# Forward pass of a four-stage graph neural network over batched node features

A Trainium2 kernel in raw Bass, and a series of changes to it. Each change is traced through the code, then its result is given.

The first `nc.Block()` loads weights and adjacency and builds masks, counts, ranks and split high/low operands on all five engines, ordered by the `made`, `loaded` and `adj_loaded` semaphores and by the counts that `link` raises. The second Block lets each engine run `walk`, which goes through its own list from `TURNS`: sixteen groups of two graphs over six buffer slots, plus one preparation group named by `PREP`. PSUM is four tensors of 1024 fp32 columns, two banks each. Tiles in PSUM are handed over by the `full` and `taken` counts, and SBUF results by the per-slot `sig` counts. The edge preparation is handed over by the `edge` counts, and writes of the first Block reach the second across the Block's end, where the engines meet.

## The inputs

The reference program's inputs, by name, type and shape:

~~~text
x: float32 [32, 512, 128]
adj: float32 [512, 512]
L0_gnn_others_weight: float32 [128, 128]
L0_gnn_self_weight: float32 [128, 128]
L0_gnn_att_weight: float32 [256, 1]
L1_gnn_Wp: float32 [128, 128]
L1_gnn_bp: float32 [128]
L1_gnn_a_src: float32 [128]
L1_gnn_a_dst: float32 [128]
L1_gnn_gat_g: float32 [128]
L1_gnn_gat_b: float32 [128]
L1_gnn_eps: float32 [1]
L1_gnn_W1: float32 [128, 128]
L1_gnn_b1: float32 [128]
L1_gnn_mlp_g: float32 [128]
L1_gnn_mlp_b: float32 [128]
L1_gnn_W2: float32 [128, 128]
L1_gnn_b2: float32 [128]
L2_gnn_W: float32 [128, 128]
L2_gnn_a: float32 [256, 1]
L2_gnn_bias: float32 [128]
L3_gnn_W: float32 [2, 128, 128]
L3_gnn_e: float32 [1, 256]
L3_gnn_bias: float32 [128]
~~~

## The kernel

This version passes the check below. Parts that the changes do not touch are left out, as marked.

~~~python
from contextlib import ExitStack
import concourse.bass as bass
from concourse import mybir
P = 128
ALU = mybir.AluOpType
ACT = mybir.ActivationFunctionType
F32 = mybir.dt.float32
F32R = mybir.dt.float32r
I32 = mybir.dt.int32
AX_X = mybir.AxisListType.X
NS = 6
G = 2
BANKS = 8
RING = 2
LN_EPS = 1e-5
NEG = -9000000000000000.0
TINY = 1e-30
STEPS = [
    ("load", 0, "sp"),
    ("stat0", 0, "dve pool"),
    ("scale0", 0, "act"),
    ("norm0", 2, "pe act"),
# ... lines 23 to 70 left out
    ("shift3", 0, "pool"),
    ("feat3", 4, "pe act dve"),
    ("agg3", 2, "pe dve"),
    ("store", 0, "sp"),
]
PREP = [
    ("eoffm", 1, "pe"),
    ("eedge", 4, "pe act"),
    ("eat", 0, "dve"),
    ("ecover", 4, "pe dve"),
    ("evalue", 4, "pe dve"),
    ("emask", 0, "dve"),
    ("esoft", 0, "act dve"),
    ("eturn", 4, "pe act dve"),
]
TURNS = {
# ... lines 87 to 90 left out
           "cfdaafffdffdfcfccceccdecddcfdfeddedffbdeeefefeffebeecffdcffbdcedfefef"),
    "act": ("g0110g2021g01244303011200341105501103015142021303221023021351033012001014114250542403105245402215314"
           "512243563222446372573644622372343473346443688668747668537537655638847748854788599755596aa9686a659798"
           "76699a76956765957997776a87ab866b6788baa77878baaa889ab9b8caac9bbd98ada8cbb898d9cab99a9adaabeeccc9cbed"
           "dcabe9cddbbce9ded9bcbeebbbcdfecfaedfacfcbdedaffdfdfcceffcdcecdeffecfdfdedffbbeedffeeefffbcdcedfcdefe"
           "fef"),
    "dve": ("102gggg1010g0g02041311200011122345040321103304110415203522013133554220223313300452411345550001012002"
           "4140011451514125530422304516154223722422626276676334466527376732334348347644386778664843886747857886"
           "736585783884987455799a9595956a99a98566a55799a99a6866775966a596aa77b667787767ab7ab988a6abbbc7ba8bb8aa"
           "7988bdab8cb8b889d9caabdcc8d9dc89bca9eacd9cad9aa9becca9ddce9ceeebddceeeddbabd9cae9ecbebfebdcffbffdbbf"
           "befccffadeaffffddebcfcccefcfcdcdfdededffcddeedffeebeeffeffefcfddcbefef"),
    "pool": ("01201043120153240135234010521430510021421562374626234736847783865384547989a596a96755a679ab67687b87bc"
           "ab98da89c8adbcae9cdde9ebc9ebdabfcfafefdcdfcebfdefcdbecfdefef"),
    "sp": ("403510617228394a5b6c7d8e9fadcbef"),
}
HOMES = ("0123456701234567012347056123412341235641702356415670415067125304304356717204356072071241207431256074"
         "3612543612354072361546150723461341634613461507234615072346150723461613450726712345016273473273250164"
# ... lines 108 to 114 left out
def bcast(ap, n):
    return ap.unsqueeze(2).to_broadcast([ap.shape[0], ap.shape[1], n])
def wide(ap):
    return ap.to_broadcast([ap.shape[0], P])
def repeat(ap, n):
    return ap.unsqueeze(1).to_broadcast([ap.shape[0], n, ap.shape[1]])
def gnn_kernel(nc, x, adj, Wo_d, Ws_d, att0_d, Wp_d, bp_d, asrc_d, adst_d, gatg_d, gatb_d, eps_d, W1_d, b1_d,
               mlpg_d, mlpb_d, W2_d, b2_d, Wq_d, att2_d, bias2_d, W3_d, e_d, bias3_d, out):
    B, N, F = x.shape
    T = N // P
    TG = T * G
    HALF = T // 2
    WD = F + 2
    GROUPS = B // G
    NE = e_d.shape[1]
    MB = NE // P
    assert F == P and G == 2 and T == 4 and B % G == 0 and TG * F == 1024
    ctx = ExitStack()
    with ctx:
        def sb(name, shape, dt=F32, stack=ctx):
            return stack.enter_context(nc.sbuf_tensor(name, shape, dt))
        def sem(name):
            return ctx.enter_context(nc.semaphore(name))
        ps = [ctx.enter_context(nc.psum_tensor(f"ps{i}", [P, 1024], F32)) for i in range(4)]
# ... lines 139 to 162 left out
        X = [sb(f"X{s}", [P, TG, F]) for s in range(NS // 2)]
# ... lines 164 to 167 left out
        loaded = {n: sem("loaded_" + n) for n in ("weights", "vectors", "rest")}
        adj_loaded = sem("adj_loaded")
        POOL_SETUP = 14
        POOL_IDENT = 10
        made = {n: sem("made_" + n) for n in (
            "pool", "adjn", "maskT", "turn", "WT_ps", "WT", "rowtot", "bprep", "wvec", "gin_hi", "counts",
            "off", "off_b", "off_col", "rowtot_b", "rank")}
        edge = {n: sem("edge_" + n) for n in ("rows", "at", "masked", "exp", "soft", "hi", "done")}
        dve_order = sem("dve_order")
        act_order = sem("act_order")
        pool_order = sem("pool_order")
        order = {}
        for e, turns in TURNS.items():
# ... lines 181 to 195 left out
            def __init__(self, name, group):
                self.name, self.group = name, group
                self.s, self.g = group % NS, group // NS
            def all_groups(self, per_group, n):
                return self.group * per_group + n
            def tile(self, name, n=0):
                return self.tile_of(name, self.group, n)
            def tile_of(self, name, group, n=0):
                return tile_at[name, group, n]
            def matrix(self, name):
                m = mat_at[name, self.group]
                before = mat_of[m - RING] if m >= RING else None
                return m % RING, m // RING, before
        def walk(e, run):
            for g, name in order[e]:
                u = Step(name, g)
                run[name](u, u.s)
        def count(it, per_group, n):
            return it * per_group + (n + 1)
# ... lines 215 to 223 left out
        Y, LOW, HE, LOWB, HT, HI, ST, US, CD, CF, CE, CS, MX, SM, DS, HS, SR = ([] for _ in range(17))
        def slot_first(s):
            with ExitStack() as sc:
                Y.append(sb(f"Y{s}", [P, TG, WD], F32, sc))
            LOW.append(sb(f"LOW{s}", [P, TG, WD], F32R))
            ST.append(sb(f"ST{s}", [P, TG, 6]))
            SM.append(sb(f"SM{s}", [P, 13, TG]))
# ... lines 231 to 268 left out
        HIB = sb("HIB", [P, TG, F], F32R)
        PT = [sb(f"PT{r}", [P, T, N]) for r in range(RING)]
# ... lines 271 to 307 left out
        VA = [he[:, :, 0:F] for he in HE]
        YF = [y[:, :, 0:F] for y in Y]
        LO = [low[:, :, 0:F] for low in LOW]
        LOB = [low[:, :, 0:F] for low in LOWB]
        S_SUM, S_DIF, S_Q, S_DD, S_VAR, S_MEAN, S_RSTD, S_INV, S_RS, S_A, S_B, S_Z, S_SHIFT = range(13)
        LNS = ["norm0", "norm1", "gat1", "mlpb1", "norm2", "norm3"]
        NLN = len(LNS)
        ln_at = {n: k for k, n in enumerate(LNS)}
        NORMED = ["norm0", "norm1", "gat1", "mlpb1", "norm2", "norm3"]
        nd_at = {n: k for k, n in enumerate(NORMED)}
        ATT = {"1": 0, "2": 1}
        HIS = {"a0": 0, "b0": 1, "1": 2, "3a": 3, "3b": 4, "3c": 5, "3d": 6}
        LOS = {"0": 0, "1": 1, "3": 2}
        def rows_of(ap, u, b):
            return ap.rearrange("b (t p) f -> b p t f", p=P)[u.all_groups(G, b)]
        def column(v):
            return v.rearrange("(p o) -> p o", o=1)
        WEIGHTS = [(Wo[:], Wo_d), (feat1w[:, 0:F], Wp_d), (feat2w[:, 0:F], Wq_d),
# ... lines 326 to 328 left out
        VECTORS = [(brow[p0:p0 + 1, k, :], v.partition_broadcast(1)) for p0 in (0, 32)
# ... lines 330 to 332 left out
        REST = [(Ws[:], Ws_d), (W1[:], W1_d), (W2[:], W2_d), (W3[:], W3_d.rearrange("k f g -> f k g")),
# ... lines 334 to 336 left out
        def rstd_of(pool, link, s, inv):
            TT, TS = nc.gpsimd.tensor_tensor, nc.gpsimd.tensor_scalar
# ... lines 339 to 355 left out
        def scaled(dst, src, s, func):
            for n in range(TG):
                a = nc.scalar.activation(dst[:, n, 0:F], src[:, n, 0:F], func, scale=SM[s][:, S_RSTD, n:n + 1],
                                         bias=SM[s][:, S_SHIFT, n:n + 1])
            return a
        with nc.Block() as block:
            @block.sync
            def _(sp):
                for t in range(T):
                    sp.dma_start(adj_raw[:, t, :], adj[t * P:(t + 1) * P, :]).then_inc(adj_loaded, 16)
                for s in range(NS // 2):
                    for b in range(G):
                        sp.dma_start(X[s][:, b::G, :],
                                     x.rearrange("b (t p) f -> b p t f", p=P)[s * G + b]).then_inc(x_loaded[s], 16)
                for dst, src in REST:
                    sp.dma_start(dst, src).then_inc(loaded["rest"], 16)
                for s in taken:
                    sp.sem_inc(s, 1)
                for s in sig["stored"]:
                    sp.sem_inc(s, 16)
                sp.wait_ge(loaded["rest"], 16 * len(REST))
            @block.gpsimd
            def _(pool):
                nc.gpsimd.memset(ident[:], 0.0).then_inc(made["pool"], 1)
                nc.gpsimd.memset(ones[:], 1.0).then_inc(made["pool"], 1)
                nc.gpsimd.memset(work1[:], 1.0).then_inc(made["pool"], 1)
                nc.gpsimd.memset(minus_half[:], -0.5).then_inc(made["pool"], 1)
                nc.gpsimd.memset(ones_r[:].bitcast(F32), 1.0).then_inc(made["pool"], 1)
                for zeros in (pick, bias_p, bias_1, bias_2):
                    nc.gpsimd.memset(zeros[:].bitcast(F32), 0.0).then_inc(made["pool"], 1)
                pool.wait_ge(made["pool"], 9)
                nc.gpsimd.affine_select(out=ident[:], in_=ident[:], compare_op=ALU.not_equal, fill=1.0, base=0,
                                        pattern=[[-1, P]], channel_multiplier=1).then_inc(made["pool"], 1)
                nc.gpsimd.affine_select(out=upper[:], in_=work1[:], compare_op=ALU.is_ge, fill=0.0, base=0,
                                        pattern=[[-P, T], [1, N]], channel_multiplier=-1).then_inc(made["pool"], 1)
                nc.gpsimd.affine_select(out=strict[:], in_=work1[:], compare_op=ALU.is_gt, fill=0.0, base=0,
                                        pattern=[[-P, T], [1, N]], channel_multiplier=-1).then_inc(made["pool"], 1)
                nc.gpsimd.iota(m_int[:], [[1, NE]], base=0, channel_multiplier=0).then_inc(made["pool"], 1)
                nc.gpsimd.iota(mc_int[:], [[P, MB]], base=0, channel_multiplier=1).then_inc(made["pool"], 1)
                order = [0]
                def link(ins):
                    order[0] += 1
                    ins.then_inc(pool_order, 1)
                    pool.wait_ge(pool_order, order[0])
                TT, TS, copy = nc.gpsimd.tensor_tensor, nc.gpsimd.tensor_scalar, nc.gpsimd.tensor_copy
                mT = maskT[:].bitcast(F32)
                pool.wait_ge(loaded["vectors"], 16 * len(VECTORS))
                link(TS(small[:, 0:1], epscol[:], 1.0, None, ALU.add))
                link(TT(epsd[:], ident[:], wide(small[:, 0:1]), ALU.mult))
                pool.wait_ge(made["maskT"], 2)
                for k in range(T):
                    a = TT(diagg[:, k, :], mT[:, k, k * P:(k + 1) * P], epsd[:], ALU.add)
                link(a)
                pool.wait_ge(made["gin_hi"], 1)
                for k in range(T):
                    a = copy(gin_hi[:, k, k * P:(k + 1) * P], diagg[:, k, :])
                link(a)
                for k in range(T):
                    TT(gin_lo[:, k, :], diagg[:, k, :], gin_hi[:, k, k * P:(k + 1) * P].bitcast(F32), ALU.subtract)
                pool.wait_ge(loaded["rest"], 16 * len(REST))
                nc.gpsimd.tensor_scalar(bias3[:], bias3[:], -1.0, None, ALU.add)
                pool.sem_clear(pool_order)
            @block.tensor
            def _(pe):
                T_, MM = nc.tensor.transpose, nc.tensor.matmul
                pe.wait_ge(made["adjn"], 1)
                pe.wait_ge(made["pool"], POOL_IDENT)
                for j in range(T):
                    for i in range(T):
                        o = (j % 2) * N + i * P
                        mm = T_(ps[j // 2][:, o:o + P], adjn[:, i, j * P:(j + 1) * P].bitcast(F32), ident[:])
                    if j % 2 == 1:
                        mm.then_inc(made["turn"], 1)
                pe.wait_ge(loaded["weights"], 16 * len(WEIGHTS))
                for n, w in enumerate((Wo, feat1w, feat2w)):
                    mm = T_(ps[2][:, N + n * P:N + (n + 1) * P], w[:, 0:F], ident[:])
                mm.then_inc(made["WT_ps"], 1)
                pe.wait_ge(made["pool"], POOL_SETUP)
                pe.wait_ge(made["counts"], 1)
                for k in range(T):
                    mm = MM(ps[3][:, N:2 * N], cntrep[:, k, :], strict[:, k, :], start=(k == 0), stop=(k == T - 1))
                mm.then_inc(made["off"], 1)
                pe.wait_ge(made["maskT"], 2)
                for j in range(T):
                    mm = MM(ps[3][:, 0:N], ones_r[:], maskT[:, j, :], start=(j == 0), stop=(j == T - 1))
                mm.then_inc(made["rowtot"], 1)
                pe.wait_ge(made["bprep"], 1)
                pe.wait_ge(made["WT"], 1)
                MM(ps[2][:, 384:386], WoT[:], att0[:], start=True, stop=True)
                MM(ps[2][:, 386:388], WpT[:], asd[:], start=True, stop=True)
                MM(ps[2][:, 388:390], WqT[:], att2[:], start=True, stop=True)
                MM(ps[2][:, 390:391], bprep[:], asum[:], start=True, stop=True).then_inc(made["wvec"], 1)
                pe.wait_ge(made["off_b"], 1)
                for i in range(T):
                    mm = MM(ps[2][:, N + 400 + i:N + 401 + i], off_b[:, i * P:(i + 1) * P], ident[:, 0:1], start=True, stop=True)
                mm.then_inc(made["off_col"], 1)
                for i in range(T):
                    for j in range(T):
                        mm = MM(ps[i // 2][:, (i % 2) * N:(i % 2 + 1) * N], maskT[:, j, i * P:(i + 1) * P],
                                upper[:, j, :], start=(j == 0), stop=(j == T - 1))
                    if i % 2 == 1:
                        mm.then_inc(made["rank"], 1)
            @block.scalar
            def _(act):
                A = nc.scalar.activation
                for dst, src in WEIGHTS:
                    act.dma_start(dst, src).then_inc(loaded["weights"], 16)
                for dst, src in VECTORS:
                    act.dma_start(dst, src).then_inc(loaded["vectors"], 16)
                for h in range(2):
                    act.wait_ge(made["turn"], h + 1)
                    for k in (2 * h, 2 * h + 1):
                        for c in range(2):
                            n = c * (N // 2)
                            o = (k % 2) * N + n
                            a = A(maskT[:, k, n:n + N // 2], ps[h][:, o:o + N // 2], ACT.Copy,
                                  accum_out=cnt_half[:, k, c:c + 1])
                    a.then_inc(made["maskT"], 1)
                act.wait_ge(made["WT_ps"], 1)
                for n, w in enumerate((WoT, WpT, WqT)):
                    a = A(w[:], ps[2][:, N + n * P:N + (n + 1) * P], ACT.Copy)
                a.then_inc(made["WT"], 1)
                act.wait_ge(made["off"], 1)
                A(off_b[:], ps[3][:, N:2 * N], ACT.Copy).then_inc(made["off_b"], 1)
                act.wait_ge(made["maskT"], 2)
                act.wait_ge(made["rowtot"], 1)
                A(rowtot_b[:], ps[3][:, 0:N], ACT.Copy).then_inc(made["rowtot_b"], 1)
                A(gin_hi[:], maskT[:].bitcast(F32), ACT.Copy).then_inc(made["gin_hi"], 1)
                for h in range(2):
                    act.wait_ge(made["rank"], h + 1)
                    A(rank[:, 2 * h:2 * h + 2, :], ps[h][:].rearrange("p (a n) -> p a n", a=2), ACT.Copy)
            @block.vector
            def _(dve):
                V = nc.vector
                order = [0]
                def link(ins):
                    order[0] += 1
                    ins.then_inc(dve_order, 1)
                    dve.wait_ge(dve_order, order[0])
                dve.wait_ge(adj_loaded, 16 * T)
                V.tensor_scalar(adjn[:], adj_raw[:], 0.0, None, ALU.is_gt).then_inc(made["adjn"], 1)
                dve.wait_ge(made["adjn"], 1)
                link(V.reduce_sum(cnt_row[:], adjn[:].bitcast(F32), AX_X))
# ... lines 499 to 502 left out
                a.then_inc(made["counts"], 1)
                dve.wait_ge(loaded["weights"], 16 * len(WEIGHTS))
                V.tensor_tensor(asum[:], asd[:, 0:1], asd[:, 1:2], ALU.add)
                V.tensor_scalar(bprep[:], ones[:], bpcol[:, 0:1], None, ALU.mult).then_inc(made["bprep"], 1)
                V.tensor_copy(adj_top[:], adjn[:, 0:HALF, :].bitcast(F32))
                V.tensor_copy(m_row[:], m_int[:])
                V.tensor_copy(m_col[:], mc_int[:])
                dve.wait_ge(made["maskT"], 2)
                mT = maskT[:].bitcast(F32)
                link(V.tensor_tensor(cnt_all[:], cnt_half[:, :, 0], cnt_half[:, :, 1], ALU.add))
# ... lines 513 to 529 left out
                V.tensor_copy(feat1w[:, F + 1:F + 2], wv[:, 2:3])
                V.tensor_copy(feat2w[:, F:F + 1], wv[:, 5:6])
                V.tensor_copy(feat2w[:, F + 1:F + 2], wv[:, 4:5])
                dve.wait_ge(loaded["vectors"], 16 * len(VECTORS))
                V.tensor_copy(e_hi[:], e_col[:])
                V.tensor_copy(bhi[32:33], brow[32:33])
                link(V.tensor_copy(chi[:], wv[:, 6:7]))
                V.tensor_tensor(e_lo[:], e_col[:], e_hi[:].bitcast(F32), ALU.subtract)
                for p0 in (0, 32):
                    V.tensor_copy(pick[p0:p0 + 1, :], ones[p0:p0 + 1, :])
                for k, bias in enumerate((bias_p, bias_1, bias_2)):
                    V.tensor_copy(bias[0:1, 0:F], brow[0:1, k, :])
                    V.tensor_tensor(bias[32:33, 0:F], brow[32:33, k, :], bhi[32:33, k, :].bitcast(F32), ALU.subtract)
                V.tensor_copy(bias_p[0:1, F + 1:F + 2], wv[0:1, 6:7])
                V.tensor_tensor(bias_p[32:33, F + 1:F + 2], wv[32:33, 6:7], chi[32:33, :].bitcast(F32), ALU.subtract)
                dve.wait_ge(made["off_col"], 1)
                link(V.tensor_copy(off_col[:], ps[2][:, N + 400:N + 400 + T]))
                dve.wait_ge(made["off_b"], 1)
                dve.wait_ge(made["rowtot_b"], 1)
                V.tensor_tensor(end_col[:], off_col[:], cnt_row[:], ALU.add)
                link(V.tensor_tensor(rowtot_b[:], rowtot_b[:], off_b[:], ALU.add))
                for i in range(T):
                    V.tensor_scalar(below[:, i, :], m_row[:], end_col[:, i:i + 1], None, ALU.is_ge)
                for m in range(MB):
                    a = V.tensor_scalar(at[:, m, :], rowtot_b[:], m_col[:, m:m + 1], None, ALU.is_le)
                link(a)
                for i in range(T):
                    V.scalar_tensor_tensor(out=row_ofT[:, i, :], in0=m_row[:], scalar=off_col[:, i:i + 1],
                                           in1=below[:, i, :], op0=ALU.is_ge, op1=ALU.subtract)
                for m in range(MB):
                    a = V.scalar_tensor_tensor(out=row_of[:, m, :], in0=off_b[:], scalar=m_col[:, m:m + 1],
                                               in1=at[:, m, :].bitcast(F32), op0=ALU.is_le, op1=ALU.subtract)
                a.then_inc(edge["rows"], 1)
                dve.sem_clear(dve_order)
        with nc.Block() as block:
            @block.sync
            def _(sp):
                def load(u, s):
                    if u.group < NS // 2:
                        return
                    if u.group < NS:
                        sp.wait_ge(edge["done"], 1)
                    sp.wait_ge(sig["stored"][s], u.g * (16 * G) + 16)
                    for b in range(G):
                        sp.dma_start(X[s][:, b::G, :], rows_of(x, u, b)).then_inc(x_loaded[s], 16)
                def store(u, s):
                    sp.wait_ge(sig["result"][s], count(u.g, 1, 0))
                    for b in range(G):
                        sp.dma_start(rows_of(out, u, b), X[s][:, b::G, :]).then_inc(sig["stored"][s], 16)
                walk("sp", {"load": load, "store": store})
                for s in range(NS):
                    sp.wait_ge(sig["stored"][s], 16 * G * ((GROUPS - s + NS - 1) // NS) + 16)
            @block.tensor
            def _(pe):
                T_ = nc.tensor.transpose
                def MM(o, w, m, start, stop):
                    return nc.tensor.matmul(o, w, m, start=start, stop=stop, skip_group_check=True)
                def open_tile(u, name, s, n=0):
                    slot, k = u.tile(name, n)
                    pe.wait_ge(taken[slot], k + 1)
                    return area[slot], full[slot]
                def turned(u, name, s, n):
                    slot, k = u.tile(name, n)
                    pe.wait_ge(taken[slot], k + 2)
                def turn_rows(u, name, s):
                    pe.wait_ge(sig["normed"][s], count(u.g, len(NORMED), nd_at[name]))
                    for b in range(G):
                        o, done = open_tile(u, name, s, b)
# ... lines 598 to 600 left out
                def blk(s, b, t):
                    return HT[s][:, b, t * P:(t + 1) * P]
# ... lines 603 to 630 left out
                def agg0(u, s):
                    pe.wait_ge(sig["lo"][s], count(u.g, len(LOS), LOS["0"]))
                    for t in range(HALF):
                        o, done = open_tile(u, "agg0", s, t)
# ... lines 635 to 673 left out
                def cmax0(u, s):
                    pe.wait_ge(sig["extent"][s], count(u.g, 2, 0))
                    o, done = open_tile(u, "cmax0", s)
                    for b in range(G):
                        mm = T_(o[:, b * P:(b + 1) * P], wide(MX[s][:, b:b + 1]), ident[:])
                    mm.then_inc(done, 1)
# ... lines 680 to 713 left out
                def gin1(u, s):
                    pe.wait_ge(sig["lo"][s], count(u.g, len(LOS), LOS["1"]))
                    for b in range(G):
                        o, done = open_tile(u, "gin1", s, b)
# ... lines 718 to 733 left out
                def eoffm(u, s):
                    pe.wait_ge(edge["rows"], 1)
                    o, done = open_tile(u, "eoffm", s)
                    for m in range(MB):
# ... lines 738 to 748 left out
                def espread(u, name, s, srcs, ready):
                    pe.wait_ge(edge["at"], ready)
                    for i in range(T):
                        o, done = open_tile(u, name, s, i)
# ... lines 753 to 756 left out
                def eturn(u, s):
                    pe.wait_ge(edge["soft"], 1)
                    for j in range(T):
                        o, done = open_tile(u, "eturn", s, j)
# ... lines 761 to 763 left out
                def agg3(u, s):
                    if u.group < NS // 2:
                        pe.wait_ge(edge["done"], 1)
                    pe.wait_ge(sig["lo"][s], count(u.g, len(LOS), LOS["3"]))
                    for t in range(T):
                        if t % 2 == 0:
# ... lines 770 to 807 left out
            def _(act):
                A = nc.scalar.activation
                def filled(u, name, s, n=0):
                    slot, k = u.tile(name, n)
                    act.wait_ge(full[slot], k + 1)
                    return area[slot], taken[slot]
# ... lines 814 to 823 left out
                def normalise(u, name, s, dst, src, func=ACT.Relu):
                    act.wait_ge(sig["rstd"][s], count(u.g, NLN, ln_at[name]))
                    scaled(dst, src, s, func).then_inc(sig["normed"][s], 1)
                def cmax0(u, s):
                    act.wait_ge(sig["extent"][s], count(u.g, 2, 1))
                    A(CE[s][:, 0:2 * TG], CF[s][:, 0:2 * TG], ACT.Exp)
                    A(CS[s][:, 0, :], CF[s][:, 0:TG], ACT.Exp).then_inc(sig["by_act"][s], 1)
                def split0(u, s):
                    act.wait_ge(sig["scaled"][s], count(u.g, 2, 0))
                    A(HI[s][:], YF[s], ACT.Copy).then_inc(sig["hi"][s], 1)
                    act.wait_ge(sig["scaled"][s], count(u.g, 2, 1))
                    if u.group > 0:
                        slot, k = u.tile_of("self0", u.group - 1, 1)
                        act.wait_ge(full[slot], k + 1)
                    A(HIB[:], VA[s], ACT.Copy).then_inc(sig["hi"][s], 1)
                def top(u, name, s):
                    n = ATT[name[-1]]
# ... lines 841 to 854 left out
                def sums2(u, s):
                    o, read = filled(u, "sums2", s)
                    A(SR[s][:], o[:, 0:G * P].rearrange("p (b f) -> p b f", b=G), ACT.Copy,
                      scale=1.0 / N).then_inc(read, 1)
# ... lines 859 to 865 left out
                def gatl1(u, s):
                    act.wait_ge(sig["gated"][s], count(u.g, 3, 0))
                    A(HI[s][:], VA[s], ACT.Relu).then_inc(sig["hi"][s], 1)
                def gin1(u, s):
                    for b in range(G):
                        o, read = filled(u, "gin1", s, b)
                        A(HT[s][:, b, :], o, ACT.Copy).then_inc(read, 1)
                def mlpa1(u, s):
                    for h in range(2):
                        o, read = filled(u, "mlpa1", s, h)
                        A(Y[s][:, 4 * h:4 * h + 4, 0:F], o.rearrange("p (r f) -> p r f", f=F), ACT.Copy).then_inc(read, 1)
                def elu2(u, s):
                    act.wait_ge(sig["gated"][s], count(u.g, 3, 2))
                    A(VA[s], YF[s], ACT.Exp).then_inc(sig["by_act"][s], 1)
                def feat3(u, s):
                    for t in range(T):
                        slot, k = u.tile("feat3", t)
# ... lines 883 to 885 left out
                def eedge(u, s):
                    act.wait_ge(edge["rows"], 1)
                    for m in range(MB):
                        o, read = filled(u, "eedge", s, m)
                        A(at[:, m, :], o, ACT.Copy).then_inc(read, 1)
                def esoft(u, s):
                    act.wait_ge(edge["masked"], 1)
                    for i in range(T):
                        a = A(work[:, i, :], v3[:, i, :], ACT.Exp, bias=rmax[:, i:i + 1], accum_out=rsum[:, i:i + 1])
                    a.then_inc(edge["exp"], 1)
                def eturn(u, s):
                    for j in range(T):
                        slot, k = u.tile("eturn", j)
                        act.wait_ge(full[slot], k + 1)
                        A(a3_hi[:, j, :], area[slot], ACT.Copy).then_inc(edge["hi"], 1)
                run = {
                    "eedge": eedge, "esoft": esoft, "eturn": eturn,
# ... lines 903 to 928 left out
            def _(pool):
                TT, TS = nc.gpsimd.tensor_tensor, nc.gpsimd.tensor_scalar
                order = [0]
                def link(ins):
                    order[0] += 1
                    ins.then_inc(pool_order, 1)
                    pool.wait_ge(pool_order, order[0])
                def rstd(u, name, s):
                    pool.wait_ge(sig["var"][s], count(u.g, NLN, ln_at[name]))
                    rstd_of(pool, link, s, name == "gat1").then_inc(sig["rstd"][s], 1)
                def coefp0(u, s):
                    pool.wait_ge(sig["by_act"][s], count(u.g, 2, 0))
                    b2 = repeat(CE[s][:, 12:16], 2)
                    def two(ap):
                        return ap.rearrange("p (h r) -> p h r", h=2)
                    TT(CS[s][:, 1, :], CE[s][:, 0:TG], CS[s][:, 0, :].bitcast(F32), ALU.subtract)
                    link(TT(two(SM[s][:, S_B, :]), two(low8[:]), b2, ALU.mult))
                    TT(two(SM[s][:, S_Q, :]), two(full8[:]), b2, ALU.mult)
                    TT(SM[s][:, S_B, :], SM[s][:, S_B, :], empty8[:], ALU.add).then_inc(sig["by_pool"][s], 1)
                def low0(u, s):
                    pool.wait_ge(sig["hi"][s], count(u.g, len(HIS), HIS["b0"]))
                    TT(LOB[s], VA[s], HIB[:].bitcast(F32), ALU.subtract).then_inc(sig["by_pool"][s], 1)
                def mean2(u, s):
                    slot, k = u.tile("sums2")
                    pool.wait_ge(taken[slot], k + 2)
                    m = HT[s][:].rearrange("p b n -> p (b n)").rearrange("p (t r) -> p t r", t=T)
                    link(TT(m, repeat(SR[s][:].rearrange("p b f -> p (b f)"), T), bcast(norow[:], G * F), ALU.mult))
                    m = HT[s][:].rearrange("p b n -> p (b n)").rearrange("p (r f) -> p r f", f=F)
                    TT(m, m, repeat(bias2[:], TG), ALU.add).then_inc(sig["by_pool"][s], 1)
                def shift3(u, s):
                    pool.wait_ge(sig["normed"][s], count(u.g, len(NORMED), nd_at["norm3"]))
                    TT(X[s][:], X[s][:], repeat(bias3[:], TG), ALU.add).then_inc(sig["by_pool"][s], 1)
                run = {
                    "coefp0": coefp0, "low0": low0, "mean2": mean2, "shift3": shift3,
                    "stat0": lambda u, s: rstd(u, "norm0", s),
                    "stat1": lambda u, s: rstd(u, "norm1", s),
                    "stat2": lambda u, s: rstd(u, "norm2", s),
                    "stat3": lambda u, s: rstd(u, "norm3", s),
                    "gats1": lambda u, s: rstd(u, "gat1", s),
                    "mlps1": lambda u, s: rstd(u, "mlpb1", s),
                }
                walk("pool", run)
            @block.vector
            def _(dve):
                V = nc.vector
                order = [0]
                def link(ins):
                    order[0] += 1
                    ins.then_inc(dve_order, 1)
                    dve.wait_ge(dve_order, order[0])
                def filled(u, name, s, n=0):
                    slot, k = u.tile(name, n)
                    dve.wait_ge(full[slot], k + 1)
                    return area[slot], taken[slot]
                def read_by_act(u, name, s, n=0):
                    slot, k = u.tile(name, n)
                    dve.wait_ge(taken[slot], k + 2)
                def stats(u, s, src, sums=None):
                    if sums is not None:
                        link(V.tensor_scalar(SM[s][:, S_INV, :], sums, TINY, None, ALU.max))
# ... lines 989 to 992 left out
                def stat0(u, s):
                    dve.wait_ge(x_loaded[s], (u.g + 1) * 16 * G)
                    stat(u, s)
                def stat(u, s):
                    stats(u, s, lambda n: X[s][:, n, :])
# ... lines 998 to 1009 left out
                def cmax0(u, s):
# ... lines 1011 to 1020 left out
                    V.tensor_tensor(CF[s][:, 12:16].rearrange("p (t b) -> p t b", b=G), d, mk,
                                    ALU.subtract).then_inc(sig["extent"][s], 1)
                def coefb0(u, s):
                    dve.wait_ge(sig["by_pool"][s], count(u.g, 4, 0))
# ... lines 1025 to 1027 left out
                    def two(ap):
                        return ap.rearrange("p (h r) -> p h r", h=2)
# ... lines 1030 to 1051 left out
                def low0(u, s):
                    dve.wait_ge(sig["hi"][s], count(u.g, len(HIS), HIS["a0"]))
                    V.tensor_tensor(LO[s], YF[s], HI[s][:].bitcast(F32), ALU.subtract).then_inc(sig["lo"][s], 1)
                def agg0(u, s):
                    tiles = [filled(u, "agg0", s, t) for t in range(HALF)]
# ... lines 1057 to 1081 left out
                def feat(u, name, s):
                    for t in range(T):
                        slot, k = u.tile(name, t)
# ... lines 1085 to 1115 left out
                def gats1(u, s):
                    for b in range(G):
                        for h in range(2):
                            read_by_act(u, "att1" + "ab"[b], s, h)
                    stats(u, s, lambda n: Y[s][:, n, 0:F], Y[s][:, :, F])
                def gat1(u, s):
                    dve.wait_ge(sig["normed"][s], count(u.g, len(NORMED), nd_at["gat1"]))
                    link(V.tensor_tensor(VA[s], VA[s], repeat(gat_g[:], TG), ALU.mult))
                    V.tensor_tensor(VA[s], VA[s], repeat(gat_b[:], TG), ALU.add).then_inc(sig["gated"][s], 1)
                def gatl1(u, s):
                    dve.wait_ge(sig["hi"][s], count(u.g, len(HIS), HIS["1"]))
                    V.scalar_tensor_tensor(out=LO[s], in0=VA[s], scalar=0.0, in1=HI[s][:].bitcast(F32),
                                           op0=ALU.max, op1=ALU.subtract).then_inc(sig["lo"][s], 1)
                def mlps1(u, s):
                    for h in range(2):
                        read_by_act(u, "mlpa1", s, h)
                    stats(u, s, lambda n: Y[s][:, n, 0:F])
# ... lines 1133 to 1160 left out
                def elu2(u, s):
                    dve.wait_ge(sig["by_act"][s], count(u.g, 2, 1))
                    link(V.scalar_tensor_tensor(out=VA[s], in0=VA[s], scalar=1.0, in1=X[s][:], op0=ALU.min,
                                                op1=ALU.add))
                    link(V.scalar_tensor_tensor(out=X[s][:], in0=YF[s], scalar=0.0, in1=VA[s], op0=ALU.max,
                                                op1=ALU.add))
                def eat(u, s):
                    o, read = filled(u, "eoffm", s)
                    V.scalar_tensor_tensor(out=m_loc[:], in0=o[:, 0:MB], scalar=-1.0, in1=m_col[:],
                                           op0=ALU.mult, op1=ALU.add).then_inc(read, 1)
                    read_by_act(u, "eoffm", s)
                    link(V.tensor_scalar(m_loc[:], m_loc[:], 1.0, None, ALU.add))
                    for m in range(MB):
                        read_by_act(u, "eedge", s, m)
                        o, read = filled(u, "eedge", s, MB + m)
                        V.scalar_tensor_tensor(out=at[:, m, :], in0=o, scalar=m_loc[:, m:m + 1],
                                               in1=at[:, m, :].bitcast(F32), op0=ALU.is_equal,
                                               op1=ALU.mult).then_inc(read, 1)
                    for m in range(MB):
                        read_by_act(u, "eedge", s, MB + m)
                    dve.sem_inc(edge["at"], 1)
                    for m in range(MB):
                        for dst, src in ((e_at_hi, e_hi), (e_at_lo, e_lo)):
                            a = V.tensor_scalar(dst[:, m, :], at[:, m, :].bitcast(F32), src[:, m:m + 1].bitcast(F32),
                                                None, ALU.mult)
                    a.then_inc(edge["at"], 1)
                def ecover(u, s):
                    for i in range(T):
                        o, read = filled(u, "ecover", s, i)
                        V.tensor_tensor(v3[:, i, :], adjn[:, i, :].bitcast(F32), o, ALU.subtract).then_inc(read, 1)
                def evalue(u, s):
                    for i in range(T):
                        read_by_act(u, "ecover", s, i)
                    for i in range(T):
                        o, read = filled(u, "evalue", s, i)
                        V.scalar_tensor_tensor(out=v3[:, i, :], in0=v3[:, i, :], scalar=e255[:, 0:1], in1=o,
                                               op0=ALU.mult, op1=ALU.add).then_inc(read, 1)
                def emask(u, s):
                    link(V.tensor_scalar(work[:], adjn[:].bitcast(F32), -1.0, -NEG, ALU.add, ALU.mult))
                    for i in range(T):
                        read_by_act(u, "evalue", s, i)
                    link(V.tensor_tensor(v3[:], v3[:], work[:], ALU.add))
                    link(V.reduce_max(rmax[:], v3[:], AX_X))
                    V.tensor_scalar(rmax[:], rmax[:], -1.0, None, ALU.mult).then_inc(edge["masked"], 1)
                def esoft(u, s):
                    dve.wait_ge(edge["exp"], 1)
                    link(V.reciprocal(rinv[:], rsum[:]))
                    link(V.tensor_tensor(v3[:], work[:], bcast(rinv[:], N), ALU.mult))
# ... lines 1209 to 1212 left out
                    for i in range(T):
                        a = V.tensor_tensor(v3[:, i, i * P:(i + 1) * P], v3[:, i, i * P:(i + 1) * P], diagv[:, i, :],
                                            ALU.subtract)
                    a.then_inc(edge["soft"], 1)
                def eturn(u, s):
                    for j in range(T):
                        dve.wait_ge(edge["hi"], j + 1)
                        o, read = filled(u, "eturn", s, j)
                        V.tensor_tensor(a3_lo[:, j, :], o, a3_hi[:, j, :].bitcast(F32), ALU.subtract).then_inc(read, 1)
                    for j in range(T):
                        read_by_act(u, "eturn", s, j)
                    dve.sem_inc(edge["done"], 1)
                def feat3(u, s):
                    if u.group < NS // 2:
                        dve.wait_ge(edge["done"], 1)
                    dve.wait_ge(sig["by_pool"][s], count(u.g, 4, 3))
                    for t in range(T):
                        slot, k = u.tile("feat3", t)
                        dve.wait_ge(sig["hi"][s], count(u.g, len(HIS), HIS["3a"] + t))
                        v, r = area[slot].rearrange("p (b c) -> p b c", b=G), slice(t * G, (t + 1) * G)
                        a = V.tensor_tensor(LO[s][:, r, :], v[:, :, F:2 * F], HI[s][:, r, :].bitcast(F32), ALU.subtract)
# ... lines 1234 to 1242 left out
                        r = slice(4 * h, 4 * h + 4)
                        V.tensor_tensor(X[s][:, r, :], X[s][:, r, :], o.rearrange("p (r f) -> p r f", f=F),
                                        ALU.add).then_inc(read, 1)
                        read_by_act(u, "agg3", s, h)
                    dve.sem_inc(sig["result"][s], 1)
                run = {
                    "eat": eat, "ecover": ecover, "evalue": evalue, "emask": emask,
                    "esoft": esoft, "eturn": eturn,
                    "stat0": stat0, "stat1": stat, "stat2": stat, "stat3": stat, "coef0": coef0, "cmax0": cmax0,
                    "coefb0": coefb0, "split0": split0, "low0": low0, "agg0": agg0, "self0": self0, "gats1": gats1,
                    "gat1": gat1, "gatl1": gatl1, "mlps1": mlps1, "mlpc1": mlpc1, "elu2": elu2,
                    "feat3": feat3, "agg3": agg3,
                    "feat1": lambda u, s: feat(u, "feat1", s),
# ... lines 1256 to 1266 left out
_INS = ["x", "adj", "L0_gnn_others_weight", "L0_gnn_self_weight", "L0_gnn_att_weight", "L1_gnn_Wp", "L1_gnn_bp",
# ... lines 1268 to 1270 left out
_OUTS = [((32, 512, 128), "float32")]
def kernel(**inputs):
# ... lines 1273 to 1278 left out
    for name in _INS:
        a = _np.ascontiguousarray(inputs[name])
        arrays[f"in_{name}_dram"] = a
        args.append(nc.dram_tensor(f"in_{name}_dram", a.shape, _mybir.dt.from_np(a.dtype), kind="ExternalInput").ap())
    for i, (shape, dtype) in enumerate(_OUTS):
        dt = _mybir.dt.from_np(_np.dtype(dtype))
        args.append(nc.dram_tensor(f"out_{i}_dram", shape, dt, kind="ExternalOutput").ap())
# ... lines 1286 to 1290 left out
~~~

## The check

Each version is built for the chip and then run in the instruction-level simulator with its race detector on. The run must end, and the outputs must be finite and agree with the reference within bounds. A version can fail by a data race (a PSUM bank conflict among them), a semaphore race, a deadlock, NaN or inf, wrong values, a read of memory that it has not written, or a refusal by the build. The simulator fills memory that was never written with NaN and refuses most reads of bytes that still belong to an earlier tile.

## Change 1, to the kernel above

This one passes the check and is taken as given; a later change starts from it.

~~~diff
--- before.py
+++ after.py
@@ -1164,6 +1164,21 @@
                                                 op1=ALU.add))
                     link(V.scalar_tensor_tensor(out=X[s][:], in0=YF[s], scalar=0.0, in1=VA[s], op0=ALU.max,
                                                 op1=ALU.add))
+                def erow(u, s):
+                    V.tensor_tensor(end_col[:], off_col[:], cnt_row[:], ALU.add)
+                    link(V.tensor_tensor(rowtot_b[:], rowtot_b[:], off_b[:], ALU.add))
+                    for i in range(T):
+                        V.tensor_scalar(below[:, i, :], m_row[:], end_col[:, i:i + 1], None, ALU.is_ge)
+                    for m in range(MB):
+                        a = V.tensor_scalar(at[:, m, :], rowtot_b[:], m_col[:, m:m + 1], None, ALU.is_le)
+                    link(a)
+                    for i in range(T):
+                        V.scalar_tensor_tensor(out=row_ofT[:, i, :], in0=m_row[:], scalar=off_col[:, i:i + 1],
+                                               in1=below[:, i, :], op0=ALU.is_ge, op1=ALU.subtract)
+                    for m in range(MB):
+                        a = V.scalar_tensor_tensor(out=row_of[:, m, :], in0=off_b[:], scalar=m_col[:, m:m + 1],
+                                                   in1=at[:, m, :].bitcast(F32), op0=ALU.is_le, op1=ALU.subtract)
+                    a.then_inc(edge["rows"], 1)
                 def eat(u, s):
                     o, read = filled(u, "eoffm", s)
                     V.scalar_tensor_tensor(out=m_loc[:], in0=o[:, 0:MB], scalar=-1.0, in1=m_col[:],
@@ -1246,7 +1261,7 @@
                         read_by_act(u, "agg3", s, h)
                     dve.sem_inc(sig["result"][s], 1)
                 run = {
-                    "eat": eat, "ecover": ecover, "evalue": evalue, "emask": emask,
+                    "erow": erow, "eat": eat, "ecover": ecover, "evalue": evalue, "emask": emask,
                     "esoft": esoft, "eturn": eturn,
                     "stat0": stat0, "stat1": stat, "stat2": stat, "stat3": stat, "coef0": coef0, "cmax0": cmax0,
                     "coefb0": coefb0, "split0": split0, "low0": low0, "agg0": agg0, "self0": self0, "gats1": gats1,
~~~

## Change 2, on top of change 1

~~~diff
--- before.py
+++ after.py
@@ -74,6 +74,7 @@
     ("store", 0, "sp"),
 ]
 PREP = [
+    ("erow", 0, "dve"),
     ("eoffm", 1, "pe"),
     ("eedge", 4, "pe act"),
     ("eat", 0, "dve"),
@@ -94,11 +95,11 @@
            "76699a76956765957997776a87ab866b6788baa77878baaa889ab9b8caac9bbd98ada8cbb898d9cab99a9adaabeeccc9cbed"
            "dcabe9cddbbce9ded9bcbeebbbcdfecfaedfacfcbdedaffdfdfcceffcdcecdeffecfdfdedffbbeedffeeefffbcdcedfcdefe"
            "fef"),
-    "dve": ("102gggg1010g0g02041311200011122345040321103304110415203522013133554220223313300452411345550001012002"
-           "4140011451514125530422304516154223722422626276676334466527376732334348347644386778664843886747857886"
-           "736585783884987455799a9595956a99a98566a55799a99a6866775966a596aa77b667787767ab7ab988a6abbbc7ba8bb8aa"
-           "7988bdab8cb8b889d9caabdcc8d9dc89bca9eacd9cad9aa9becca9ddce9ceeebddceeeddbabd9cae9ecbebfebdcffbffdbbf"
-           "befccffadeaffffddebcfcccefcfcdcdfdededffcddeedffeebeeffeffefcfddcbefef"),
+    "dve": ("g102gggg1010g0g0204131120001112234504032110330411041520352201313355422022331330045241134555000101200"
+           "2414001145151412553042230451615422372242262627667633446652737673233434834764438677866484388674785788"
+           "6736585783884987455799a9595956a99a98566a55799a99a6866775966a596aa77b667787767ab7ab988a6abbbc7ba8bb8a"
+           "a7988bdab8cb8b889d9caabdcc8d9dc89bca9eacd9cad9aa9becca9ddce9ceeebddceeeddbabd9cae9ecbebfebdcffbffdbb"
+           "fbefccffadeaffffddebcfcccefcfcdcdfdededffcddeedffeebeeffeffefcfddcbefef"),
     "pool": ("01201043120153240135234010521430510021421562374626234736847783865384547989a596a96755a679ab67687b87bc"
            "ab98da89c8adbcae9cdde9ebc9ebdabfcfafefdcdfcebfdefcdbecfdefef"),
     "sp": ("403510617228394a5b6c7d8e9fadcbef"),
@@ -171,7 +172,7 @@
         POOL_IDENT = 10
         made = {n: sem("made_" + n) for n in (
             "pool", "adjn", "maskT", "turn", "WT_ps", "WT", "rowtot", "bprep", "wvec", "gin_hi", "counts",
-            "off", "off_b", "off_col", "rowtot_b", "rank")}
+            "off", "off_b", "off_col", "rowtot_b", "rank", "wv")}
         edge = {n: sem("edge_" + n) for n in ("rows", "at", "masked", "exp", "soft", "hi", "done")}
         dve_order = sem("dve_order")
         act_order = sem("act_order")
@@ -397,21 +398,6 @@
                     order[0] += 1
                     ins.then_inc(pool_order, 1)
                     pool.wait_ge(pool_order, order[0])
-                TT, TS, copy = nc.gpsimd.tensor_tensor, nc.gpsimd.tensor_scalar, nc.gpsimd.tensor_copy
-                mT = maskT[:].bitcast(F32)
-                pool.wait_ge(loaded["vectors"], 16 * len(VECTORS))
-                link(TS(small[:, 0:1], epscol[:], 1.0, None, ALU.add))
-                link(TT(epsd[:], ident[:], wide(small[:, 0:1]), ALU.mult))
-                pool.wait_ge(made["maskT"], 2)
-                for k in range(T):
-                    a = TT(diagg[:, k, :], mT[:, k, k * P:(k + 1) * P], epsd[:], ALU.add)
-                link(a)
-                pool.wait_ge(made["gin_hi"], 1)
-                for k in range(T):
-                    a = copy(gin_hi[:, k, k * P:(k + 1) * P], diagg[:, k, :])
-                link(a)
-                for k in range(T):
-                    TT(gin_lo[:, k, :], diagg[:, k, :], gin_hi[:, k, k * P:(k + 1) * P].bitcast(F32), ALU.subtract)
                 pool.wait_ge(loaded["rest"], 16 * len(REST))
                 nc.gpsimd.tensor_scalar(bias3[:], bias3[:], -1.0, None, ALU.add)
                 pool.sem_clear(pool_order)
@@ -533,7 +519,9 @@
                 dve.wait_ge(loaded["vectors"], 16 * len(VECTORS))
                 V.tensor_copy(e_hi[:], e_col[:])
                 V.tensor_copy(bhi[32:33], brow[32:33])
-                link(V.tensor_copy(chi[:], wv[:, 6:7]))
+                V.tensor_copy(chi[:], wv[:, 6:7])
+                link(V.tensor_scalar(small[:, 0:1], epscol[:], 1.0, None, ALU.add))
+                link(V.tensor_scalar(epsd[:], ident[:], small[:, 0:1], None, ALU.mult))
                 V.tensor_tensor(e_lo[:], e_col[:], e_hi[:].bitcast(F32), ALU.subtract)
                 for p0 in (0, 32):
                     V.tensor_copy(pick[p0:p0 + 1, :], ones[p0:p0 + 1, :])
@@ -542,24 +530,18 @@
                     V.tensor_tensor(bias[32:33, 0:F], brow[32:33, k, :], bhi[32:33, k, :].bitcast(F32), ALU.subtract)
                 V.tensor_copy(bias_p[0:1, F + 1:F + 2], wv[0:1, 6:7])
                 V.tensor_tensor(bias_p[32:33, F + 1:F + 2], wv[32:33, 6:7], chi[32:33, :].bitcast(F32), ALU.subtract)
+                for k in range(T):
+                    a = V.tensor_tensor(diagg[:, k, :], mT[:, k, k * P:(k + 1) * P], epsd[:], ALU.add)
+                link(a)
+                dve.wait_ge(made["gin_hi"], 1)
+                for k in range(T):
+                    a = V.tensor_copy(gin_hi[:, k, k * P:(k + 1) * P], diagg[:, k, :])
+                link(a)
+                for k in range(T):
+                    V.tensor_tensor(gin_lo[:, k, :], diagg[:, k, :], gin_hi[:, k, k * P:(k + 1) * P].bitcast(F32),
+                                    ALU.subtract)
                 dve.wait_ge(made["off_col"], 1)
-                link(V.tensor_copy(off_col[:], ps[2][:, N + 400:N + 400 + T]))
-                dve.wait_ge(made["off_b"], 1)
-                dve.wait_ge(made["rowtot_b"], 1)
-                V.tensor_tensor(end_col[:], off_col[:], cnt_row[:], ALU.add)
-                link(V.tensor_tensor(rowtot_b[:], rowtot_b[:], off_b[:], ALU.add))
-                for i in range(T):
-                    V.tensor_scalar(below[:, i, :], m_row[:], end_col[:, i:i + 1], None, ALU.is_ge)
-                for m in range(MB):
-                    a = V.tensor_scalar(at[:, m, :], rowtot_b[:], m_col[:, m:m + 1], None, ALU.is_le)
-                link(a)
-                for i in range(T):
-                    V.scalar_tensor_tensor(out=row_ofT[:, i, :], in0=m_row[:], scalar=off_col[:, i:i + 1],
-                                           in1=below[:, i, :], op0=ALU.is_ge, op1=ALU.subtract)
-                for m in range(MB):
-                    a = V.scalar_tensor_tensor(out=row_of[:, m, :], in0=off_b[:], scalar=m_col[:, m:m + 1],
-                                               in1=at[:, m, :].bitcast(F32), op0=ALU.is_le, op1=ALU.subtract)
-                a.then_inc(edge["rows"], 1)
+                V.tensor_copy(off_col[:], ps[2][:, N + 400:N + 400 + T])
                 dve.sem_clear(dve_order)
         with nc.Block() as block:
             @block.sync
~~~

The change moves the row computations into a vector step `erow` opening the second block, moves the `diagg`/`gin_hi`/`gin_lo` chain from Pool to the vector engine, and adds semaphore `wv`. Two things are to be checked: whether `off_b`, `rowtot_b` and `off_col` are complete and all `erow` buffers keep their storage when it runs, and whether the moved chain follows the writes of `ident`, `maskT` and `gin_hi`.

Act writes `off_b`, `rowtot_b` and `gin_hi` in that order on a strict FIFO queue, and DVE now waits for `made["gin_hi"]` at 1, behind both earlier copies. DVE copies `off_col` after `made["off_col"]`; the first Block's end separates that copy from `erow`. `PREP` gives DVE 7 steps, `TURNS["dve"]` has 7 `g`, and `erow` comes first.

Until `erow` ends, Act's first step `eedge` stands at `edge["rows"]`, SP's first, the load of group 4, at `edge["done"]`, and Pool's `stat0` at `sig["var"][0]`, the vector statistics queued behind `erow`. PE writes only PSUM, and `x` loads of the first Block that are still in flight write `X`, which `ctx` holds. Nothing overwrites the SBUF inputs, and `edge["rows"]` gets its one increment.

Pool raises `made["pool"]` to 9 with memsets and to 10 with `ident`. PE waits for `POOL_IDENT`, 10, before its transposes; Act's `maskT` copies wait for `made["turn"]`; DVE waits for `made["maskT"]` at 2. `ident` and `maskT` therefore precede the chain. `link` separates `small`, `epsd` and `diagg`, the `made["gin_hi"]` wait precedes the diagonal writes, and a `link` precedes `gin_lo`.

Verdict: it passes the check.

Result: the version passed the check.

## Change 3, on top of change 2

~~~diff
--- before.py
+++ after.py
@@ -172,7 +172,7 @@
         POOL_IDENT = 10
         made = {n: sem("made_" + n) for n in (
             "pool", "adjn", "maskT", "turn", "WT_ps", "WT", "rowtot", "bprep", "wvec", "gin_hi", "counts",
-            "off", "off_b", "off_col", "rowtot_b", "rank", "wv")}
+            "off", "off_b", "off_col", "rowtot_b", "rank")}
         edge = {n: sem("edge_" + n) for n in ("rows", "at", "masked", "exp", "soft", "hi", "done")}
         dve_order = sem("dve_order")
         act_order = sem("act_order")
@@ -431,16 +431,16 @@
                 MM(ps[2][:, 386:388], WpT[:], asd[:], start=True, stop=True)
                 MM(ps[2][:, 388:390], WqT[:], att2[:], start=True, stop=True)
                 MM(ps[2][:, 390:391], bprep[:], asum[:], start=True, stop=True).then_inc(made["wvec"], 1)
-                pe.wait_ge(made["off_b"], 1)
-                for i in range(T):
-                    mm = MM(ps[2][:, N + 400 + i:N + 401 + i], off_b[:, i * P:(i + 1) * P], ident[:, 0:1], start=True, stop=True)
-                mm.then_inc(made["off_col"], 1)
                 for i in range(T):
                     for j in range(T):
                         mm = MM(ps[i // 2][:, (i % 2) * N:(i % 2 + 1) * N], maskT[:, j, i * P:(i + 1) * P],
                                 upper[:, j, :], start=(j == 0), stop=(j == T - 1))
                     if i % 2 == 1:
                         mm.then_inc(made["rank"], 1)
+                pe.wait_ge(made["off_b"], 1)
+                for i in range(T):
+                    mm = MM(ps[2][:, N + 400 + i:N + 401 + i], off_b[:, i * P:(i + 1) * P], ident[:, 0:1], start=True, stop=True)
+                mm.then_inc(made["off_col"], 1)
             @block.scalar
             def _(act):
                 A = nc.scalar.activation
@@ -464,9 +464,9 @@
                 act.wait_ge(made["off"], 1)
                 A(off_b[:], ps[3][:, N:2 * N], ACT.Copy).then_inc(made["off_b"], 1)
                 act.wait_ge(made["maskT"], 2)
+                A(gin_hi[:], maskT[:].bitcast(F32), ACT.Copy).then_inc(made["gin_hi"], 1)
                 act.wait_ge(made["rowtot"], 1)
-                A(rowtot_b[:], ps[3][:, 0:N], ACT.Copy).then_inc(made["rowtot_b"], 1)
-                A(gin_hi[:], maskT[:].bitcast(F32), ACT.Copy).then_inc(made["gin_hi"], 1)
+                A(rowtot_b[:], ps[3][:, 0:N], ACT.Copy)
                 for h in range(2):
                     act.wait_ge(made["rank"], h + 1)
                     A(rank[:, 2 * h:2 * h + 2, :], ps[h][:].rearrange("p (a n) -> p a n", a=2), ACT.Copy)
~~~

The change removes semaphore `wv`, issues the rank matmuls before the `off_col` matmuls, copies `gin_hi` before the `rowtot` wait, and drops the increment of `made["rowtot_b"]`. Two things are to be checked: whether every reader of `rowtot_b` is ordered after its copy without `made["rowtot_b"]`, and whether the rank matmuls write `ps[0]` and `ps[1]` only after the `maskT` copies have read them.

Act writes `rowtot_b` from `ps[3][:, 0:N]` behind `act.wait_ge(made["rowtot"], 1)`. In the version it starts from, the readers sit in `erow`: the in-place add of `off_b` and, after its `link`, the `ALU.is_le` compares into `at`. `erow` belongs to the second Block, and all engines meet at the end of the first, after Act's copy. That boundary orders copy before add with no count needed. The `gin_hi` copy still follows `made["maskT"]` at 2 and raises `made["gin_hi"]` once for DVE.

The transposes fill `ps[0]` and `ps[1]`; Act's copies for `h` = 0 and 1 raise `made["maskT"]` to 2. PE waits for 2 above its `made["rowtot"]` matmuls, which still stand before the rank matmuls, so both tensors have been read.

Act raises `made["off_b"]` before its waits on `made["rowtot"]` and `made["rank"]`, so PE's later wait opens. The `off_col` matmuls use columns 912 to 915 of `ps[2]`, while Act's `rank` copies read `ps[0]` and `ps[1]`: separate banks.

Verdict: it passes the check.

Result: the version passed the check.

## Change 4, to the kernel above

~~~diff
--- before.py
+++ after.py
@@ -478,9 +478,9 @@
                 act.wait_ge(made["off"], 1)
                 A(off_b[:], ps[3][:, N:2 * N], ACT.Copy).then_inc(made["off_b"], 1)
                 act.wait_ge(made["maskT"], 2)
+                A(gin_hi[:], maskT[:].bitcast(F32), ACT.Copy).then_inc(made["gin_hi"], 1)
                 act.wait_ge(made["rowtot"], 1)
-                A(rowtot_b[:], ps[3][:, 0:N], ACT.Copy).then_inc(made["rowtot_b"], 1)
-                A(gin_hi[:], maskT[:].bitcast(F32), ACT.Copy).then_inc(made["gin_hi"], 1)
+                A(rowtot_b[:], ps[3][:, 0:N], ACT.Copy)
                 for h in range(2):
                     act.wait_ge(made["rank"], h + 1)
                     A(rank[:, 2 * h:2 * h + 2, :], ps[h][:].rearrange("p (a n) -> p a n", a=2), ACT.Copy)
~~~

The change moves the scalar engine's `gin_hi` copy ahead of its wait on `made["rowtot"]` and removes the increment of `made["rowtot_b"]` from the `rowtot_b` copy. Two things are to be checked: whether the `gin_hi` copy reads `maskT` only after all of it is written, and whether every wait on `made["rowtot_b"]` can be satisfied.

Act itself writes `maskT`, with 8 copies out of `ps[0]` and `ps[1]`; the fourth and the eighth raise `made["maskT"]` to 2. `act.wait_ge(made["maskT"], 2)` stands directly above the moved `gin_hi` copy, so that copy reads a complete `maskT`. Pool's wait on `made["gin_hi"]` at 1 still receives its increment.

DVE passes `made["off_col"]` and `made["off_b"]` and comes to `dve.wait_ge(made["rowtot_b"], 1)`. The increment for it stood on Act's copy of `ps[3][:, 0:N]`, and the diff strips it, so the count stays 0. The `end_col` add, the `rowtot_b` add and the increment of `edge["rows"]` are queued behind this wait and never run.

Act continues: PE raises `made["rank"]` to 2, Act makes its two `rank` copies and reaches the end of the first Block, as PE, Pool and SP do. There the engines meet, so four wait for DVE, while DVE waits for an increment that Act has passed without giving. The kernel deadlocks before the second Block.

Verdict: it deadlocks.

Result: the version deadlocked.

~~~text
DeadlockException: Deadlock detected!
simulate(): machine quiescent with 17 timeline(s) still parked — deadlock:
  core 0 I-303: parked on SemWait { wait: SyncWait { sync_type: semaphore, id: 118, ant_name: Some("made_rowtot_b"), wait_mode: sem_ge_imm, wait_value: Some(1), wait_reg: None }, receive_overhead_ns: 7 }
  core 0 I-304: parked on DeviceAcquire { device: Engine { engine: DVE, component: WAIT_STAGE }, role: OTHER, parts: DeviceParts { mask: 65535, mode: 0 } }
  core 0 I-306: parked on DeviceAcquire { device: Engine { engine: DVE, component: WAIT_STAGE }, role: OTHER, parts: DeviceParts { mask: 65535, mode: 0 } }
  core 0 I-307: parked on DeviceAcquire { device: Engine { engine: DVE, component: WAIT_STAGE }, role: OTHER, parts: DeviceParts { mask: 65535, mode: 0 } }
[cut]
~~~

## Change 5, on top of change 2

~~~diff
--- before.py
+++ after.py
@@ -172,7 +172,7 @@
         POOL_IDENT = 10
         made = {n: sem("made_" + n) for n in (
             "pool", "adjn", "maskT", "turn", "WT_ps", "WT", "rowtot", "bprep", "wvec", "gin_hi", "counts",
-            "off", "off_b", "off_col", "rowtot_b", "rank", "wv")}
+            "off", "off_b", "off_col", "rowtot_b", "rank")}
         edge = {n: sem("edge_" + n) for n in ("rows", "at", "masked", "exp", "soft", "hi", "done")}
         dve_order = sem("dve_order")
         act_order = sem("act_order")
@@ -431,16 +431,16 @@
                 MM(ps[2][:, 386:388], WpT[:], asd[:], start=True, stop=True)
                 MM(ps[2][:, 388:390], WqT[:], att2[:], start=True, stop=True)
                 MM(ps[2][:, 390:391], bprep[:], asum[:], start=True, stop=True).then_inc(made["wvec"], 1)
-                pe.wait_ge(made["off_b"], 1)
-                for i in range(T):
-                    mm = MM(ps[2][:, N + 400 + i:N + 401 + i], off_b[:, i * P:(i + 1) * P], ident[:, 0:1], start=True, stop=True)
-                mm.then_inc(made["off_col"], 1)
                 for i in range(T):
                     for j in range(T):
                         mm = MM(ps[i // 2][:, (i % 2) * N:(i % 2 + 1) * N], maskT[:, j, i * P:(i + 1) * P],
                                 upper[:, j, :], start=(j == 0), stop=(j == T - 1))
                     if i % 2 == 1:
                         mm.then_inc(made["rank"], 1)
+                pe.wait_ge(made["off_b"], 1)
+                for i in range(T):
+                    mm = MM(ps[2][:, N + 400 + i:N + 401 + i], off_b[:, i * P:(i + 1) * P], ident[:, 0:1], start=True, stop=True)
+                mm.then_inc(made["off_col"], 1)
             @block.scalar
             def _(act):
                 A = nc.scalar.activation
~~~

The change removes semaphore `wv` and issues the tensor engine's rank matmuls before its wait on `made["off_b"]` and the `off_col` matmuls. Two things are to be checked: whether the rank matmuls write `ps[0]` and `ps[1]` only after the scalar engine's `maskT` copies have read them, and whether the waits on `made["off_b"]`, `made["rank"]` and `made["off_col"]` form no cycle between engines.

PE's transposes put `j` = 0, 1 in `ps[0]` and `j` = 2, 3 in `ps[1]`, raising `made["turn"]` after each pair. Act waits for that count, makes four `maskT` copies per half, and the last of each half raises `made["maskT"]`. Act's queue is strict FIFO, so the value 2 stands behind all 8 reads. PE executes `pe.wait_ge(made["maskT"], 2)` above the `made["rowtot"]` matmuls, and the rank matmuls come later in that queue in the new order too. They overwrite `ps[0]` and `ps[1]` after the reads.

Act raises `made["off_b"]` after `made["off"]`, ahead of its waits on `made["rowtot"]` and `made["rank"]`. PE raises `made["off"]`, `made["rowtot"]` and then `made["rank"]` to 2 before it waits for `made["off_b"]`. That wait opens, the four matmuls raise `made["off_col"]` to 1, and DVE's copy of `off_col` goes on. Neither Act nor PE waits for `made["off_col"]`, so the chain has no cycle.

Act's `rank` copies read `ps[0]` and `ps[1]`, while the `off_col` matmuls write columns 912 to 915 of `ps[2]`, in another bank.

Verdict: it passes the check.

Result: the version passed the check.
